# A change to a kernel

A Trainium2 kernel in Tile for eight cores. Each change is traced through the code before it is run; then its result is given, and at the end why.

## The inputs

From the reference program:

~~~python
kernel_name = 'mk_adaln_d1_jaxref_r8_4f4051'
~~~

The reference program's inputs, by name, type and shape, before any split over the cores:

~~~text
L0_attn_x: bfloat16 [4, 256, 256]
L0_attn_Wq: bfloat16 [256, 256]
L0_attn_bq: bfloat16 [256]
L0_attn_Wk: bfloat16 [256, 256]
L0_attn_bk: bfloat16 [256]
L0_attn_Wv: bfloat16 [256, 256]
L0_attn_bv: bfloat16 [256]
L0_attn_Wo: bfloat16 [256, 256]
L0_attn_bo: bfloat16 [256]
L0_ffn_w_router: bfloat16 [8, 256]
L0_ffn_wg: bfloat16 [8, 640, 256]
L0_ffn_wu: bfloat16 [8, 640, 256]
L0_ffn_wd: bfloat16 [8, 256, 640]
L0_ffn_sg: bfloat16 [2, 640, 256]
L0_ffn_su: bfloat16 [2, 640, 256]
L0_ffn_sd: bfloat16 [2, 256, 640]
L0_c: bfloat16 [4, 256]
L0_wmod: bfloat16 [256, 1536]
~~~

## The kernel

This version passes the check below.

~~~python
import math
from concourse import mybir, masks
import concourse.bass as bass
BF = mybir.dt.bfloat16
FH = mybir.dt.float16
F32 = mybir.dt.float32
AF = mybir.ActivationFunctionType
OP = mybir.AluOpType
AX = mybir.AxisListType
GROUPS = [list(range(8))]
ALL = ("core_a", "core_b", "hbm")
BIG = 1.0e9
WARM = 28
def input_shard_spec():
    return {
        "L0_attn_x": (("core_a", "core_b"), None, None),
        "L0_c": (("core_a", "core_b"), None),
        "L0_ffn_wg": (ALL, None, None),
        "L0_ffn_wu": (ALL, None, None),
        "L0_ffn_wd": (ALL, None, None),
        "L0_ffn_sg": ("core_a", ("core_b", "hbm"), None),
        "L0_ffn_su": ("core_a", ("core_b", "hbm"), None),
        "L0_ffn_sd": (None, ALL, None),
    }
class InOrder:
    pinned = True
    def __init__(self, tc, engine):
        self.tc, self.engine = tc, engine
    def __getattr__(self, name):
        call = getattr(self.engine, name)
        def ordered(*args, **kw):
            ins = call(*args, **kw)
            return self.tc.keep_in_program_order(ins) if InOrder.pinned else ins
        return ordered
def kernel(tc, ins, outs):
    nc = tc.nc
    pe, act, dve = (InOrder(tc, e) for e in (nc.tensor, nc.scalar, nc.vector))
    out = outs[0]
    x_d = ins["L0_attn_x"]
    with (
        tc.sbuf_pool(name="sb", bufs=1) as sb,
        tc.sbuf_pool(name="rot", bufs=2) as rot,
        tc.sbuf_pool(name="act3", bufs=4) as act3,
        tc.psum_pool(name="pS", bufs=3) as pS,
        tc.psum_pool(name="pX", bufs=1) as pX,
        tc.psum_pool(name="pP", bufs=2) as pP,
        tc.psum_pool(name="pM", bufs=1) as pM,
        tc.psum_pool(name="pW", bufs=1) as pW,
    ):
        def S(shape, dt=BF, name=None):
            return sb.tile(shape, dt, name=name)
        xt = S([128, 2, 256], name="xt")
        cT = S([128, 2], name="cT")
        wmod = S([128, 2, 1536], name="wmod")
        wm_d = ins["L0_wmod"].rearrange("(k p) n -> p k n", p=128)
        wn = {k: S([128, 2, 256], name="n" + k) for k in ("Wk", "Wq", "Wv", "Wo")}
        bcb = S([128, 2, 2], name="bcb")
        bco = S([128, 2], name="bco")
        brow = {k: S([1, 256], name="r" + k) for k in ("bv",)}
        sgn = S([80, 2, 256], name="sgn")
        sun = S([80, 2, 256], name="sun")
        sdn = S([64, 640], name="sdn")
        wgn = S([128, 5, 256], name="wgn")
        wun = S([128, 5, 256], name="wun")
        wdn = S([128, 2, 640], name="wdn")
        wrn = S([8, 256], name="wrn")
        def load_w(k):
            nc.sync.dma_start(out=wn[k][:], in_=ins["L0_attn_" + k].rearrange("(o p) c -> p o c", p=128))
        nc.scalar.dma_start(out=cT[:], in_=ins["L0_c"][0].rearrange("(k p) -> p k", p=128))
        nc.sync.dma_start(out=xt[:], in_=x_d[0].rearrange("(b p) f -> p b f", p=128))
        load_w("Wk")
        load_w("Wq")
        nc.sync.dma_start(out=wmod[:, :, 0:512], in_=wm_d[:, :, 0:512])
        load_w("Wv")
        nc.sync.dma_start(out=sgn[:], in_=ins["L0_ffn_sg"][0].rearrange("(n p) c -> p n c", p=80))
        nc.sync.dma_start(out=sun[:], in_=ins["L0_ffn_su"][0].rearrange("(n p) c -> p n c", p=80))
        nc.sync.dma_start(out=sdn[:], in_=ins["L0_ffn_sd"].rearrange("j h i -> (j h) i"))
        nc.sync.dma_start(out=brow["bv"][:], in_=ins["L0_attn_bv"].rearrange("(o h) -> o h", o=1))
        nc.sync.dma_start(out=wgn[:], in_=ins["L0_ffn_wg"][0].rearrange("(m p) c -> p m c", p=128))
        nc.sync.dma_start(out=wun[:], in_=ins["L0_ffn_wu"][0].rearrange("(m p) c -> p m c", p=128))
        nc.sync.dma_start(out=wdn[:], in_=ins["L0_ffn_wd"][0].rearrange("(o p) i -> p o i", p=128))
        nc.sync.dma_start(out=wmod[:, :, 512:1536], in_=wm_d[:, :, 512:1536])
        load_w("Wo")
        nc.sync.dma_start(out=bco[:], in_=ins["L0_attn_bo"].rearrange("(g p) -> p g", p=128))
        nc.sync.dma_start(out=wrn[:], in_=ins["L0_ffn_w_router"][:, :])
        zeros = S([128, 512], name="zeros")
        ones = S([1, 128], name="ones")
        nhalf = S([128, 2], F32, name="nhalf")
        warm = S([1, 1], F32, name="warm")
        dve.memset(ones[:], 1.0)
        dve.memset(zeros[:], 0.0)
        dve.memset(nhalf[:], -0.5)
        ebase = S([128, 8], F32, name="ebase")
        dve.memset(ebase[:], math.e)
        act.activation(warm[:], ones[:, 0:1], AF.Exp)
        identf = S([128, 128], F32, name="identf")
        ident = S([128, 128], name="ident")
        identh = S([128, 128], FH, name="identh")
        masks.make_identity(nc, identf[:])
        par_v = nc.vector.partition_id() % 2
        par_g = nc.gpsimd.partition_id() % 2
        srcS = S([128, 4, 128], name="srcS")
        maskS = S([128, 2, 128], name="maskS")
        nc.gpsimd.memset(srcS[:, 1, :], BIG)
        for i, sg_ in ((0, -1), (2, 1), (3, -1)):
            nc.gpsimd.affine_select(out=srcS[:, i, :], in_=zeros[:, 0:128], compare_op=OP.is_ge, fill=BIG, base=0,
                                    pattern=[[sg_, 128]], channel_multiplier=-sg_)
        def pm_tile():
            return pM.tile([128, 512], F32, name="pm")
        def pw_tile(dt=F32):
            return pW.tile([128, 512 if dt == F32 else 1024], dt, name="pw")
        count = {"ps": 0}
        def ps_tile(dt=F32):
            count["ps"] += 1
            pool = pX if count["ps"] % 4 == 0 and "fill" not in count else pS
            return pool.tile([128, 512 if dt == F32 else 1024], dt, name="ps")
        def pp_tile(dt=F32):
            return pP.tile([128, 512], dt, name="pp")
        def pp_tile_b(dt=BF):
            return pP.tile([128, 1024], dt, name="pp")
        def tps(dst_ps, src, np_in):
            pe.transpose(dst_ps, src, ident[0:np_in, 0:np_in])
        po = pm_tile()
        def fill(n, cols=128):
            for i in range(n):
                pe.matmul(po[:, 384:384 + cols], lhsT=zeros[:, 0:128], rhs=zeros[:, 0:cols], start=True, stop=True)
        fill(WARM)
        par_pe = nc.tensor.partition_id() % 2
        sc1 = S([128, 2], F32, name="sc1")
        scf = S([128, 2], F32, name="scf")
        scT = S([128, 2, 2], name="scT")
        modT = S([128, 10], F32, name="modT")
        st = S([128, 2, 6], F32, name="st")
        mv = S([128, 2, 2], F32, name="mv")
        rs = S([128, 2], F32, name="rs")
        xn = S([128, 2, 256], F32, name="xn")
        dve.tensor_scalar(sc1[:], cT[:], -1.0, 87.0, op0=OP.mult, op1=OP.min)
        act.activation(sc1[:], sc1[:], AF.Exp)
        for i, k in ((0, "bk"), (1, "bq")):
            act.dma_start(out=bcb[:, i, :], in_=ins["L0_attn_" + k].rearrange("(g p) -> p g", p=128))
        dve.bn_stats(st[:, 0, :], xt[:, 0, :])
        dve.bn_stats(st[:, 1, :], xt[:, 1, :])
        dve.tensor_scalar(sc1[:], sc1[:], 1.0, None, op0=OP.add)
        dve.bn_aggr(mv[:, 0, :], st[:, 0, :])
        dve.bn_aggr(mv[:, 1, :], st[:, 1, :])
        dve.reciprocal(sc1[:], sc1[:])
        dve.tensor_scalar(rs[:], mv[:, :, 1:2].rearrange("p b o -> p (b o)"), 1e-5, None, op0=OP.add)
        tc.keep_in_program_order(nc.gpsimd.tensor_tensor(rs[:], rs[:], nhalf[:], op=OP.pow))
        nc.gpsimd.tensor_copy(maskS[:], srcS[:, bass.ds(par_g * 2, 2), :])
        dve.tensor_copy(ident[:], identf[:])
        dve.tensor_tensor(scf[:], cT[:], sc1[:], op=OP.mult)
        dve.tensor_copy(identh[:], identf[:])
        dve.tensor_copy(scT[:, :, 0], scf[:])
        dve.tensor_tensor(scT[:, :, 1], scf[:], scT[:, :, 0], op=OP.subtract)
        evm = S([128, 2], F32, name="evm")
        for t in range(2):
            dve.tensor_reduce(evm[:, t:t + 1], identf[:].rearrange("p (a t d) -> p t a d", t=2, d=16)[:, t],
                              axis=AX.XY, op=OP.add)
        dve.tensor_scalar(evm[:], evm[:], -0.25, None, op0=OP.mult)
        def mod_cols(base, pm, n_cols=4):
            for n in range(n_cols):
                for k in range(2):
                    for s in range(2):
                        pe.matmul(pm[:, n:n + 1], lhsT=wmod[:, k, base + n * 128:base + (n + 1) * 128],
                                  rhs=scT[:, k, s:s + 1], start=(k == 0 and s == 0), stop=(k == 1 and s == 1))
        def mod_evac(half, pm):
            dve.tensor_copy(modT[:, 4 * half:4 * half + 2], pm[:, 0:2])
            dve.tensor_scalar(modT[:, 4 * half + 2:4 * half + 4], pm[:, 2:4], 1.0, None, op0=OP.add)
        wT = {}
        def attn_weight(k, copy, pw):
            attn_weight_mm(k, pw)
            attn_weight_copy(k, copy, pw)
        def attn_weight_mm(k, pw):
            wT[k] = S([128, 2, 256], name="t" + k)
            for c in range(2):
                for o in range(2):
                    tps(pw[:, c * 256 + o * 128:c * 256 + (o + 1) * 128], wn[k][:, o, c * 128:(c + 1) * 128], 128)
        def attn_weight_copy(k, copy, pw):
            copy(wT[k][:].rearrange("p c o -> p (c o)"), pw[:, 0:512])
        attn_weight("Wk", act.copy, ps_tile(BF))
        attn_weight("Wq", act.copy, ps_tile(BF))
        mod_cols(0, po[:, 272:276])
        ph = [pp_tile() for c in range(2)]
        for b in range(2):
            dve.tensor_scalar(xn[:, b, :], xt[:, b, :], mv[:, b, 0:1], rs[:, b:b + 1], op0=OP.subtract, op1=OP.mult)
        mod_evac(0, po[:, 272:276])
        for b in range(2):
            for c in (1, 0):
                pe.transpose(ph[c][:, b * 128:(b + 1) * 128], xn[:, b, c * 128:(c + 1) * 128], identf[:])
        hf = S([128, 2, 256], F32, name="hf")
        hT = S([128, 2, 2, 256], name="hT")
        def hi_part(c):
            act.activation(hT[:, 0, c, :], ph[c][:, 0:256], AF.Identity, bias=modT[:, c:c + 1], scale=modT[:, 2 + c:3 + c])
        def f32_part(c):
            dve.tensor_scalar(hf[:, c, :], ph[c][:, 0:256], modT[:, 2 + c:3 + c], modT[:, c:c + 1], op0=OP.mult, op1=OP.add)
        def lo_part(c):
            dve.tensor_tensor(hT[:, 1, c, :], hf[:, c, :], hT[:, 0, c, :], op=OP.subtract)
        bcol = S([128, 2, 2], F32, name="bcol")
        dve.tensor_copy(bcol[:], bcb[:])
        hi_part(1)
        f32_part(0)
        hi_part(0)
        f32_part(1)
        lo_part(1)
        lo_part(0)
        pwv = ps_tile(BF)
        attn_weight_mm("Wv", pwv)
        sgT = S([128, 2, 8, 160], name="sgT")
        suT = S([128, 2, 8, 160], name="suT")
        sdT = S([128, 10, 8, 32], name="sdT")
        sgm = S([128, 2, 160], name="sgm")
        sum_ = S([128, 2, 160], name="sum_")
        sdm = S([128, 10, 32], name="sdm")
        def shared_weights():
            pw = pw_tile(BF)
            for i, src in enumerate((sgn, sun)):
                for c in range(2):
                    for n in range(2):
                        o = i * 320 + c * 160 + n * 80
                        tps(pw[:, o:o + 80], src[:, n, c * 128:(c + 1) * 128], 80)
            for m in range(5):
                tps(pw[:, 640 + m * 64:640 + (m + 1) * 64], sdn[:, m * 128:(m + 1) * 128], 64)
            return pw
        def shared_gather(pw):
            act.copy(sgm[:].rearrange("p c i -> p (c i)"), pw[:, 0:320])
            act.copy(sum_[:].rearrange("p c i -> p (c i)"), pw[:, 320:640])
        def shared_bcast(pw):
            act.copy(sdm[:].rearrange("p (j m) h -> p m j h", j=2),
                     pw[:, 640:960].rearrange("p (m j h) -> p m j h", m=5, j=2))
            with tc.collective(replica_groups=GROUPS, shared_outs=[sgT[:], suT[:], sdT[:]], sems=1, stream="w") as cc:
                inc = 0
                for dst, src in ((sgT, sgm), (suT, sum_), (sdT, sdm)):
                    inc += cc.remote_dma_broadcast_einops(dst[:], src[:], remote_sem=cc.sems[0], repeat="R p c i -> S p c R i")
                cc.wait_inc(cc.sems[0], inc, acquire=[sgT[:], suT[:], sdT[:]])
        wall = [S([128, 8, 768], name=f"wall{m}") for m in range(5)]
        wmine = [S([128, 768], name=f"wmine{m}") for m in range(5)]
        pieces = {}
        def piece_mm(m, pool):
            pw = pieces[m] = pool(BF)
            for i, src in enumerate((wgn, wun)):
                for c in range(2):
                    tps(pw[:, i * 256 + c * 128:i * 256 + (c + 1) * 128], src[:, m, c * 128:(c + 1) * 128], 128)
            for o in range(2):
                tps(pw[:, 512 + o * 128:512 + (o + 1) * 128], wdn[:, o, m * 128:(m + 1) * 128], 128)
        def piece(m, copy, pool=pw_tile):
            piece_mm(m, pool)
            piece_send(m, copy)
        def piece_send(m, copy):
            copy(wmine[m][:], pieces[m][:, 0:768])
            with tc.collective(replica_groups=GROUPS, shared_outs=[wall[m][:]], sems=1, stream=f"e{m}") as cc:
                inc = cc.remote_dma_broadcast_einops(wall[m][:], wmine[m][:], remote_sem=cc.sems[0], repeat="R p f -> S p R f")
                cc.wait_inc(cc.sems[0], inc, acquire=[wall[m][:]])
        pw_shared = shared_weights()
        shared_gather(pw_shared)
        KT = S([128, 2, 256], F32, name="KT")
        QT = S([128, 2, 2, 128], F32, name="QT")
        Va = S([128, 2, 16, 33], FH, name="Va")
        nc.gpsimd.memset(Va[:, :, :, 16:17], 1.0)
        HL = [(0, 1), (0, 0), (1, 1), (1, 0)]
        pk, pq = {}, {}
        def k_mm(g, i):
            s, c = HL[i]
            pe.matmul(pk[g][:, 0:256], lhsT=wT["Wk"][:, c, g * 128:(g + 1) * 128],
                      rhs=hT[:, s, c, :], start=(i == 0), stop=(i == 3))
        def q_mm(g, i):
            s, c = HL[i]
            pe.matmul(pq[g][:, 0:128], lhsT=wT["Wq"][:, c, g * 128:(g + 1) * 128],
                      rhs=hT[:, s, c, bass.ds(par_pe * 128, 128)], start=(i == 0), stop=(i == 3))
        def v_mm(b, i):
            s, c = HL[i]
            pe.matmul(pv[b], lhsT=hT[:, s, c, b * 128:(b + 1) * 128], rhs=wT["Wv"][:, c, :], start=False, stop=(b == 1 and i == 3))
        def qk_evac(g):
            act.activation(KT[:, g, :], pk[g][:, 0:256], AF.Identity, bias=bcol[:, 0, g:g + 1])
            for t in range(2):
                dve.tensor_scalar(QT[:, g, t, :], pq[g][:, 0:128], bcol[:, 1, g:g + 1], evm[:, t:t + 1],
                                  op0=OP.add, op1=OP.mult)
        pk[0], pq[0], pk[1] = ps_tile(), ps_tile(), pp_tile()
        for i in range(4):
            k_mm(0, i)
            q_mm(0, i)
        shared_bcast(pw_shared)
        attn_weight_copy("Wv", dve.tensor_copy, pwv)
        qk_evac(0)
        pq[1] = pw_tile()
        for i in range(4):
            k_mm(1, i)
            q_mm(1, i)
        qk_evac(1)
        gb = S([128, 256], F32, name="gb")
        gtmp = S([128, 256], F32, name="gtmp")
        gpos = S([128, 256], F32, name="gpos")
        scB = S([128, 2, 2, 128], name="scB")
        nc.gpsimd.tensor_copy(scB[:], scT[:].unsqueeze(3).to_broadcast([128, 2, 2, 128]))
        bob = S([128, 2, 128], name="bob")
        wrf = S([8, 256], F32, name="wrf")
        def gates_mm(pg):
            for k in range(2):
                for s in range(2):
                    pe.matmul(pg[:, 0:256], lhsT=scB[:, k, s, :], rhs=wmod[:, k, 1280:1536],
                              start=(k == 0 and s == 0), stop=(k == 1 and s == 1))
        def clamp_a():
            dve.tensor_scalar(gpos[:], gtmp[:], 0.0, None, op0=OP.is_ge)
            dve.tensor_scalar(gb[:], gtmp[:], -0.25, None, op0=OP.min)
        def clamp_b():
            dve.tensor_scalar(gtmp[:], gtmp[:], 0.25, None, op0=OP.max)
        def clamp_c():
            dve.copy_predicated(gb[:], gpos[:].bitcast(mybir.dt.uint32), gtmp[:])
        gac = S([128, 3, 2], F32, name="gac")
        dgf = S([128, 2, 128], F32, name="dgf")
        dg = S([128, 2, 2, 128], name="dg")
        def gate_weights():
            g = modT[:, 8:10]
            pl = InOrder(tc, nc.gpsimd)
            pl.tensor_scalar(gac[:, 0, :], g, 0.0, None, op0=OP.is_ge)
            pl.tensor_scalar(gac[:, 1, :], g, -0.25, None, op0=OP.min)
            pl.tensor_scalar(gac[:, 2, :], g, 0.25, None, op0=OP.max)
            pl.tensor_tensor(gac[:, 2, :], gac[:, 2, :], gac[:, 1, :], op=OP.subtract)
            pl.tensor_tensor(gac[:, 2, :], gac[:, 2, :], gac[:, 0, :], op=OP.mult)
            pl.tensor_tensor(gac[:, 1, :], gac[:, 2, :], gac[:, 1, :], op=OP.add)
            for o in range(2):
                pl.tensor_scalar(dgf[:, o, :], identf[:], gac[:, 1, o:o + 1], None, op0=OP.mult)
            pl.tensor_copy(dg[:, 0], dgf[:])
            pl.tensor_tensor(dg[:, 1], dgf[:], dg[:, 0], op=OP.subtract)
            pl.tensor_copy(wrf[:], wrn[:])
            pl.tensor_copy(bob[:], bco[:].unsqueeze(2).to_broadcast([128, 2, 128]))
        wog = S([128, 2, 2, 256], name="wog")
        def wo_mm(pwo):
            for c in range(2):
                for o in range(2):
                    for s in range(2):
                        pe.matmul(pwo[:, c * 256 + o * 128:c * 256 + (o + 1) * 128], lhsT=wn["Wo"][:, o, c * 128:(c + 1) * 128],
                                  rhs=dg[:, s, o, :], start=(s == 0), stop=(s == 1))
        def wo_hi(pwo):
            act.copy(wog[:, 0].rearrange("p c o -> p (c o)"), pwo[:, 0:512])
        def wo_lo(pwo):
            dve.tensor_tensor(wog[:, 1].rearrange("p c o -> p (c o)"), pwo[:, 0:512], wog[:, 0].rearrange("p c o -> p (c o)"), op=OP.subtract)
        pss = {}
        def scores(units):
            for u in units:
                pss[u] = ps_tile()
            for t in range(2):
                for u in units:
                    g, j = u // 4, u % 4
                    pe.matmul(pss[u][:, t * 256:(t + 1) * 256], lhsT=QT[32 * j:32 * j + 32, g, t, :],
                              rhs=KT[32 * j:32 * j + 32, g, :], start=True, stop=True, tile_position=(32 * j, 0))
        scores((0, 1, 2, 3))
        pvt = pp_tile()
        pv = [pvt[:, b * 256:(b + 1) * 256] for b in range(2)]
        for b in range(2):
            pe.matmul(pv[b], lhsT=ones[:], rhs=brow["bv"][:], start=(b == 0), stop=False)
        for b in range(2):
            for i in range(4):
                v_mm(b, i)
        nm = S([128, 8, 2], F32, name="nm")
        P = S([128, 8, 2, 256], FH, name="P")
        PT = S([128, 8, 2, 2, 128], FH, name="PT")
        nS = S([128, 4, 2, 256], F32, name="nS")
        def row_max(u):
            for t in range(2):
                dve.tensor_tensor_reduce(out=nS[:, u % 4, t, :], in0=maskS[:].rearrange("p b k -> p (b k)"),
                                         in1=pss[u][:, t * 256:(t + 1) * 256], scale=1.0, scalar=3.0e38, op0=OP.add, op1=OP.min,
                                         accum_out=nm[:, u, t:t + 1])
        def exps(u):
            for t in range(2):
                act.activation(P[:, u, t, :], nS[:, u % 4, t, :], AF.Exp, bias=nm[:, u, t:t + 1], scale=-1.0)
        pts = {}
        def p_transpose(u):
            pts[u] = pp_tile(FH)
            for t in range(2):
                for b in range(2):
                    pe.transpose(pts[u][:, t * 256 + b * 128:t * 256 + (b + 1) * 128], P[:, u, t, b * 128:(b + 1) * 128], identh[:])
        def p_copy(u, copy):
            copy(PT[:, u].rearrange("p t b q -> p (t b q)"), pts[u][:])
        def values(u):
            for t in range(2):
                h = 2 * u + t
                for b in range(2):
                    pe.matmul(po[:, h * 17:(h + 1) * 17], lhsT=PT[:, u, t, b, :], rhs=Va[:, b, h, 0:17], start=(b == 0), stop=False)
                    pe.matmul(po[:, h * 17:h * 17 + 16], lhsT=PT[:, u, t, b, :], rhs=Va[:, b, h, 17:33], start=False, stop=(b == 1))
        def v_lo(b):
            dve.tensor_tensor(Va[:, b, :, 17:33], pv[b].rearrange("p (h d) -> p h d", d=16), Va[:, b, :, 0:16], op=OP.subtract)
        def v_hi(b):
            act.copy(Va[:, b, :, 0:16], pv[b].rearrange("p (h d) -> p h d", d=16))
        row_max(0)
        exps(0)
        v_hi(0)
        v_hi(1)
        row_max(1)
        exps(1)
        p_transpose(0)
        mod_cols(512, po[:, 280:286], 6)
        row_max(2)
        exps(2)
        dve.tensor_copy(modT[:, 8:10], po[:, 280:282])
        mod_evac(1, po[:, 282:286])
        gate_weights()
        v_lo(0)
        v_lo(1)
        piece(0, act.copy)
        scores((4, 5))
        p_copy(0, dve.tensor_copy)
        row_max(3)
        exps(3)
        p_transpose(1)
        p_copy(1, dve.tensor_copy)
        p_transpose(2)
        values(0)
        scores((6, 7))
        row_max(4)
        exps(4)
        p_copy(2, dve.tensor_copy)
        fill(2)
        p_transpose(3)
        values(1)
        row_max(5)
        exps(5)
        pwo = ps_tile()
        wo_mm(pwo)
        p_copy(3, dve.tensor_copy)
        p_transpose(4)
        wo_hi(pwo)
        values(2)
        row_max(6)
        exps(6)
        piece_mm(1, pw_tile)
        p_copy(4, dve.tensor_copy)
        p_transpose(5)
        values(3)
        pg = ps_tile()
        gates_mm(pg)
        wrT = S([128, 2, 8], F32, name="wrT")
        for c in range(2):
            pe.transpose(pg[:, 256 + c * 8:256 + (c + 1) * 8], wrf[:, c * 128:(c + 1) * 128], identf[0:8, 0:8])
        row_max(7)
        exps(7)
        piece_send(1, act.copy)
        act.activation(warm[:], ones[:, 0:1], AF.Silu)
        act.copy(gtmp[:], pg[:, 0:256])
        act.copy(wrT[:].rearrange("p c e -> p (c e)"), pg[:, 256:272])
        pf = pX.tile([128, 512], F32, name="ps")
        count["fill"] = 1
        def fill2(n):
            for i in range(n):
                pe.matmul(pf[:, 0:128], lhsT=hT[:, 0, 0, 0:128], rhs=hT[:, 0, 1, 0:128], start=True, stop=True)
        p_copy(5, dve.tensor_copy)
        values(4)
        fill2(3)
        values(5)
        p_transpose(6)
        p_copy(6, dve.tensor_copy)
        p_transpose(7)
        p_copy(7, dve.tensor_copy)
        wo_lo(pwo)
        values(6)
        fill2(3)
        values(7)
        px = ps_tile()
        pe.matmul(px[:, 0:256], lhsT=ident[:], rhs=xt[:, bass.ds(par_pe, 1), :].rearrange("p o f -> p (o f)"), start=True, stop=False)
        for s in range(2):
            for o in range(2):
                pe.matmul(px[:, o * 128:(o + 1) * 128], lhsT=bob[:, o, :], rhs=dg[:, s, o, :], start=False, stop=False)
        piece_mm(2, pp_tile_b)
        fill2(2)
        ob = S([128, 256], F32, name="ob")
        rcp = S([128, 16], F32, name="rcp")
        pov = po[:, 0:272].rearrange("p (h d) -> p h d", d=17)
        dve.reciprocal(rcp[:], pov[:, :, 16:17].rearrange("p h o -> p (h o)"))
        dve.tensor_tensor(ob[:].rearrange("p (h d) -> p h d", d=16), pov[:, :, 0:16],
                          rcp[:].unsqueeze(2).to_broadcast([128, 16, 16]), op=OP.mult)
        oT = S([128, 2, 2, 128], name="oT")
        pot = ps_tile()
        for c in range(2):
            pe.transpose(pot[:, c * 128:(c + 1) * 128], ob[:, c * 128:(c + 1) * 128], identf[:])
        fill2(9)
        act.copy(oT[:, 0].rearrange("p c q -> p (c q)"), pot[:, 0:256])
        dve.tensor_tensor(oT[:, 1].rearrange("p c q -> p (c q)"), pot[:, 0:256], oT[:, 0].rearrange("p c q -> p (c q)"), op=OP.subtract)
        for i, (s, w, c) in enumerate(((0, 0, 0), (0, 0, 1), (0, 1, 0), (0, 1, 1), (1, 0, 0), (1, 0, 1))):
            pe.matmul(px[:, 0:256], lhsT=oT[:, s, c, :], rhs=wog[:, w, c, :], start=False, stop=(i == 5))
        piece_send(2, act.copy)
        x1p = px[:, 0:256]
        x1 = S([128, 256], F32, name="x1")
        st2 = S([128, 6], F32, name="st2")
        mv2 = S([128, 2], F32, name="mv2")
        rs2 = S([128, 1], F32, name="rs2")
        dve.bn_stats(st2[:], x1p)
        dve.bn_aggr(mv2[:], st2[:])
        dve.tensor_scalar(rs2[:], mv2[:, 1:2], 1e-5, None, op0=OP.add)
        tc.keep_in_program_order(nc.gpsimd.tensor_tensor(rs2[:], rs2[:], nhalf[:, 0:1], op=OP.pow))
        clamp_a()
        fill2(4)
        piece_mm(3, pp_tile_b)
        fill2(8)
        piece_mm(4, pw_tile)
        fill2(9)
        xn2 = S([128, 256], F32, name="xn2")
        dve.tensor_scalar(xn2[:], x1p, mv2[:, 0:1], rs2[:], op0=OP.subtract, op1=OP.mult)
        clamp_b()
        h2b = S([128, 2, 128], name="h2b")
        h2f = S([128, 2, 128], F32, name="h2f")
        ph2 = [ps_tile() for c in range(2)]
        for c in range(2):
            pe.transpose(ph2[c][:, 0:128], xn2[:, c * 128:(c + 1) * 128], identf[:])
        fill2(8)
        act.activation(h2b[:, 0, :], ph2[0][:, 0:128], AF.Identity, bias=modT[:, 4:5], scale=modT[:, 6:7])
        dve.tensor_scalar(h2b[:, 1, :], ph2[1][:, 0:128], modT[:, 7:8], modT[:, 5:6], op0=OP.mult, op1=OP.add)
        act.activation(h2f[:, 0, :], ph2[0][:, 0:128], AF.Identity, bias=modT[:, 4:5], scale=modT[:, 6:7])
        dve.tensor_scalar(h2f[:, 1, :], ph2[1][:, 0:128], modT[:, 7:8], modT[:, 5:6], op0=OP.mult, op1=OP.add)
        clamp_c()
        piece_send(3, act.copy)
        sgf = sgT[:].rearrange("p c r i -> p c (r i)")
        suf = suT[:].rearrange("p c r i -> p c (r i)")
        sdf = sdT[:].rearrange("p m r h -> p m (r h)")
        prl = pp_tile()
        ysh = pm_tile()
        accs = {"s": ysh[:, 0:256]}
        opened, left = set(), {}
        def bank_of(e):
            return "s" if e == "s" else (e // 2 if e < 6 else e)
        def chunk(e, m):
            if e == "s":
                return ([sgf[:, c, m * 128:(m + 1) * 128] for c in range(2)], [suf[:, c, m * 128:(m + 1) * 128] for c in range(2)], sdf[:, m, :])
            return ([wall[m][:, e, c * 128:(c + 1) * 128] for c in range(2)],
                    [wall[m][:, e, 256 + c * 128:256 + (c + 1) * 128] for c in range(2)], wall[m][:, e, 512:768])
        seq = [("s", m) for m in range(10)] + [(e, m) for m in range(3) for e in range(6)]
        seq += [(e + i, m) for e in (0, 2, 4) for m in (3, 4) for i in range(2)] + [(e, m) for e in (6, 7) for m in range(5)]
        groups = [seq[i:i + 2] for i in range(0, len(seq) - 2, 2)] + [seq[-2:-1], seq[-1:]]
        for e, m in seq:
            left[bank_of(e)] = left.get(bank_of(e), 0) + 1
        pgu, acts = {}, {}
        def gate_up(k):
            pgu[k] = pS.tile([128, 512], F32, name="ps")
            for i, (e, m) in enumerate(groups[k]):
                for c in range(2):
                    pe.matmul(pgu[k][:, i * 128:(i + 1) * 128], lhsT=chunk(e, m)[0][c], rhs=h2b[:, c, :], start=(c == 0), stop=(c == 1))
            for i, (e, m) in enumerate(groups[k]):
                for c in range(2):
                    pe.matmul(pgu[k][:, 256 + i * 128:256 + (i + 1) * 128], lhsT=chunk(e, m)[1][c], rhs=h2b[:, c, :], start=(c == 0), stop=(c == 1))
        def glu(k):
            n = len(groups[k]) * 128
            gs = rot.tile([128, 256], BF, name="gs")
            acts[k] = act3.tile([128, 256], BF, name="act")
            act.activation(gs[:, 0:n], pgu[k][:, 0:n], AF.Silu)
            dve.tensor_tensor(acts[k][:, 0:n], gs[:, 0:n], pgu[k][:, 256:256 + n], op=OP.mult)
        def down(k):
            done = []
            for i, (e, m) in enumerate(groups[k]):
                if e not in accs:
                    if e == 0:
                        t = pX.tile([128, 512], F32, name="ps")
                        accs[0], accs[1] = t[:, 0:256], t[:, 256:512]
                    elif e < 6:
                        t = pp_tile()
                        accs[e], accs[e + 1] = t[:, 0:256], t[:, 256:512]
                    else:
                        accs[e] = (pm_tile() if e == 6 else pw_tile())[:, 0:256]
                b = bank_of(e)
                left[b] -= 1
                pe.matmul(accs[e], lhsT=acts[k][:, i * 128:(i + 1) * 128], rhs=chunk(e, m)[2], start=(b not in opened), stop=(left[b] == 0))
                opened.add(b)
                if left[b] == 0:
                    done.append(b)
            return done
        sc = S([128, 8], F32, name="sc")
        top = S([128, 8], F32, name="top")
        rep = S([128, 8], F32, name="rep")
        dn = S([128, 1], F32, name="dn")
        comb = S([128, 8], F32, name="comb")
        t2 = S([128, 256], F32, name="t2")
        rgb = S([128, 256], F32, name="rgb")
        acc = S([128, 256], F32, name="acc")
        ofin = S([128, 256], name="ofin")
        def router1():
            for c in range(2):
                pe.matmul(prl[:, 0:8], lhsT=h2f[:, c, :], rhs=wrT[:, c, :], start=(c == 0), stop=(c == 1))
            dve.tensor_scalar(sc[:], prl[:, 0:8], -1.0, 87.0, op0=OP.mult, op1=OP.min)
            tc.keep_in_program_order(nc.gpsimd.tensor_tensor(sc[:], ebase[:], sc[:], op=OP.pow))
        def router2():
            dve.tensor_scalar(sc[:], sc[:], 1.0, None, op0=OP.add)
            dve.reciprocal(sc[:], sc[:])
            dve.max(top[:], sc[:])
        def router3():
            dve.tensor_tensor(dn[:], top[:, 0:1], top[:, 1:2], op=OP.add)
            dve.memset(top[:, 2:8], -5.0)
            dve.reciprocal(dn[:], dn[:])
        def router4():
            dve.match_replace(rep[:], top[:], sc[:], -1.0)
            dve.tensor_scalar(rep[:], rep[:], 0.0, None, op0=OP.is_lt)
            dve.scalar_tensor_tensor(comb[:], sc[:], dn[:], rep[:], op0=OP.mult, op1=OP.mult)
        def combine(b):
            if b == "s":
                dve.tensor_tensor(acc[:], accs["s"], rgb[:], op=OP.add)
                return
            for e in ((2 * b, 2 * b + 1) if b < 3 else (b,)):
                queue.append(e)
        def combine_one():
            e = queue.pop(0)
            dve.scalar_tensor_tensor(acc[:], accs[e], comb[:, e:e + 1], acc[:], op0=OP.mult, op1=OP.add)
        def recip(i):
            dve.reciprocal(rgb[:, i * 64:(i + 1) * 64], gb[:, i * 64:(i + 1) * 64])
        queue = []
        side = {0: router1, 1: lambda: recip(0), 2: lambda: recip(1), 3: lambda: recip(2), 4: lambda: recip(3),
                5: lambda: dve.tensor_tensor(rgb[:], x1[:], rgb[:], op=OP.mult), 7: router2, 8: router3, 9: router4}
        for k in range(len(groups) + 2):
            if k < len(groups):
                gate_up(k)
                if queue:
                    combine_one()
                glu(k)
            if k in side:
                side[k]()
            if k == 0:
                act.copy(x1[:], x1p)
            if k == 3:
                piece_send(4, act.copy)
            if k >= 2:
                for b in down(k - 2):
                    combine(b)
        while queue:
            combine_one()
        dve.tensor_tensor(ofin[:], acc[:], gb[:], op=OP.mult)
        oall = S([128, 8, 256], name="oall")
        outv = out.rearrange("b s f -> (b s) f").rearrange("(r p) f -> p r f", p=128)
        halves = [(oall[i * 64:(i + 1) * 64], slice(i * 64, (i + 1) * 64)) for i in range(2)]
        for i, (o, sl) in enumerate(halves):
            with tc.collective(replica_groups=GROUPS, shared_outs=[o], sems=1, stream=f"o{i}") as cc:
                inc = cc.remote_dma_broadcast_einops(o, ofin[sl], remote_sem=cc.sems[0], repeat="R p f -> S p R f")
                cc.wait_inc(cc.sems[0], inc, acquire=[o])
            nc.sync.dma_start(out=outv[sl], in_=o)
~~~

## The check

Each version is built for the chip and then run in the instruction-level simulator with its race detector on. The run must end, and the outputs must be finite and agree with the reference within bounds. A version can fail by a data race, a semaphore race, a deadlock, NaN or inf, wrong values, a read of memory that it has not written, or a refusal by the build. The simulator fills memory that was never written with NaN and refuses most reads of bytes that still belong to an earlier tile. Tile gives a tile its slot at its first write; tiles of one tag take their slots in the order in which the code first writes them, while other ready work may be reordered; a deadlock over slots is found when the kernel is built.

## Change 1, to the kernel above

~~~diff
--- before.py
+++ after.py
@@ -10,7 +10,7 @@
 GROUPS = [list(range(8))]
 ALL = ("core_a", "core_b", "hbm")
 BIG = 1.0e9
-WARM = 28
+WARM = 33
 def input_shard_spec():
     return {
         "L0_attn_x": (("core_a", "core_b"), None, None),
@@ -196,13 +196,13 @@
         def lo_part(c):
             dve.tensor_tensor(hT[:, 1, c, :], hf[:, c, :], hT[:, 0, c, :], op=OP.subtract)
         bcol = S([128, 2, 2], F32, name="bcol")
-        dve.tensor_copy(bcol[:], bcb[:])
         hi_part(1)
         f32_part(0)
         hi_part(0)
         f32_part(1)
         lo_part(1)
         lo_part(0)
+        dve.tensor_copy(bcol[:], bcb[:])
         pwv = ps_tile(BF)
         attn_weight_mm("Wv", pwv)
         sgT = S([128, 2, 8, 160], name="sgT")
@@ -336,13 +336,13 @@
             dve.tensor_tensor(wog[:, 1].rearrange("p c o -> p (c o)"), pwo[:, 0:512], wog[:, 0].rearrange("p c o -> p (c o)"), op=OP.subtract)
         pss = {}
         def scores(units):
-            for u in units:
-                pss[u] = ps_tile()
             for t in range(2):
                 for u in units:
                     g, j = u // 4, u % 4
-                    pe.matmul(pss[u][:, t * 256:(t + 1) * 256], lhsT=QT[32 * j:32 * j + 32, g, t, :],
-                              rhs=KT[32 * j:32 * j + 32, g, :], start=True, stop=True, tile_position=(32 * j, 0))
+                    if u % 2 == 0:
+                        pss[u // 2, t] = ps_tile()
+                    pe.matmul(pss[u // 2, t][:, (u % 2) * 256:(u % 2 + 1) * 256], lhsT=QT[32 * j:32 * j + 32, g, t, :],
+                              rhs=KT[32 * j:32 * j + 32, g, :], start=(u % 2 == 0), stop=(u % 2 == 1), tile_position=(32 * j, 0))
         scores((0, 1, 2, 3))
         pvt = pp_tile()
         pv = [pvt[:, b * 256:(b + 1) * 256] for b in range(2)]
@@ -355,14 +355,12 @@
         P = S([128, 8, 2, 256], FH, name="P")
         PT = S([128, 8, 2, 2, 128], FH, name="PT")
         nS = S([128, 4, 2, 256], F32, name="nS")
-        def row_max(u):
-            for t in range(2):
-                dve.tensor_tensor_reduce(out=nS[:, u % 4, t, :], in0=maskS[:].rearrange("p b k -> p (b k)"),
-                                         in1=pss[u][:, t * 256:(t + 1) * 256], scale=1.0, scalar=3.0e38, op0=OP.add, op1=OP.min,
-                                         accum_out=nm[:, u, t:t + 1])
-        def exps(u):
-            for t in range(2):
-                act.activation(P[:, u, t, :], nS[:, u % 4, t, :], AF.Exp, bias=nm[:, u, t:t + 1], scale=-1.0)
+        def row_max(u, t):
+            dve.tensor_tensor_reduce(out=nS[:, u % 4, t, :], in0=maskS[:].rearrange("p b k -> p (b k)"),
+                                     in1=pss[u // 2, t][:, (u % 2) * 256:(u % 2 + 1) * 256], scale=1.0, scalar=3.0e38, op0=OP.add, op1=OP.min,
+                                     accum_out=nm[:, u, t:t + 1])
+        def exps(u, t):
+            act.activation(P[:, u, t, :], nS[:, u % 4, t, :], AF.Exp, bias=nm[:, u, t:t + 1], scale=-1.0)
         pts = {}
         def p_transpose(u):
             pts[u] = pp_tile(FH)
@@ -381,16 +379,22 @@
             dve.tensor_tensor(Va[:, b, :, 17:33], pv[b].rearrange("p (h d) -> p h d", d=16), Va[:, b, :, 0:16], op=OP.subtract)
         def v_hi(b):
             act.copy(Va[:, b, :, 0:16], pv[b].rearrange("p (h d) -> p h d", d=16))
-        row_max(0)
-        exps(0)
+        def soft(u, t):
+            row_max(u, t)
+            exps(u, t)
+        pf = None
+        def fill2(n):
+            for i in range(n):
+                pe.matmul(pf[:, 0:128], lhsT=hT[:, 0, 0, 0:128], rhs=hT[:, 0, 1, 0:128], start=True, stop=True)
+        soft(0, 0)
+        soft(1, 0)
+        soft(0, 1)
         v_hi(0)
         v_hi(1)
-        row_max(1)
-        exps(1)
         p_transpose(0)
         mod_cols(512, po[:, 280:286], 6)
-        row_max(2)
-        exps(2)
+        soft(1, 1)
+        soft(2, 0)
         dve.tensor_copy(modT[:, 8:10], po[:, 280:282])
         mod_evac(1, po[:, 282:286])
         gate_weights()
@@ -399,55 +403,46 @@
         piece(0, act.copy)
         scores((4, 5))
         p_copy(0, dve.tensor_copy)
-        row_max(3)
-        exps(3)
+        soft(3, 0)
         p_transpose(1)
+        soft(2, 1)
+        soft(3, 1)
         p_copy(1, dve.tensor_copy)
         p_transpose(2)
         values(0)
         scores((6, 7))
-        row_max(4)
-        exps(4)
+        soft(4, 0)
+        soft(5, 0)
         p_copy(2, dve.tensor_copy)
         fill(2)
         p_transpose(3)
         values(1)
-        row_max(5)
-        exps(5)
+        soft(4, 1)
+        soft(5, 1)
         pwo = ps_tile()
         wo_mm(pwo)
         p_copy(3, dve.tensor_copy)
         p_transpose(4)
         wo_hi(pwo)
         values(2)
-        row_max(6)
-        exps(6)
-        piece_mm(1, pw_tile)
+        soft(6, 0)
+        soft(7, 0)
         p_copy(4, dve.tensor_copy)
         p_transpose(5)
+        piece_mm(1, pw_tile)
         values(3)
-        pg = ps_tile()
-        gates_mm(pg)
-        wrT = S([128, 2, 8], F32, name="wrT")
-        for c in range(2):
-            pe.transpose(pg[:, 256 + c * 8:256 + (c + 1) * 8], wrf[:, c * 128:(c + 1) * 128], identf[0:8, 0:8])
-        row_max(7)
-        exps(7)
+        soft(6, 1)
+        soft(7, 1)
         piece_send(1, act.copy)
         act.activation(warm[:], ones[:, 0:1], AF.Silu)
-        act.copy(gtmp[:], pg[:, 0:256])
-        act.copy(wrT[:].rearrange("p c e -> p (c e)"), pg[:, 256:272])
         pf = pX.tile([128, 512], F32, name="ps")
         count["fill"] = 1
-        def fill2(n):
-            for i in range(n):
-                pe.matmul(pf[:, 0:128], lhsT=hT[:, 0, 0, 0:128], rhs=hT[:, 0, 1, 0:128], start=True, stop=True)
         p_copy(5, dve.tensor_copy)
         values(4)
         fill2(3)
-        values(5)
         p_transpose(6)
         p_copy(6, dve.tensor_copy)
+        values(5)
         p_transpose(7)
         p_copy(7, dve.tensor_copy)
         wo_lo(pwo)
@@ -471,11 +466,17 @@
         pot = ps_tile()
         for c in range(2):
             pe.transpose(pot[:, c * 128:(c + 1) * 128], ob[:, c * 128:(c + 1) * 128], identf[:])
-        fill2(9)
+        pg = ps_tile()
+        gates_mm(pg)
+        wrT = S([128, 2, 8], F32, name="wrT")
+        for c in range(2):
+            pe.transpose(pg[:, 256 + c * 8:256 + (c + 1) * 8], wrf[:, c * 128:(c + 1) * 128], identf[0:8, 0:8])
         act.copy(oT[:, 0].rearrange("p c q -> p (c q)"), pot[:, 0:256])
         dve.tensor_tensor(oT[:, 1].rearrange("p c q -> p (c q)"), pot[:, 0:256], oT[:, 0].rearrange("p c q -> p (c q)"), op=OP.subtract)
         for i, (s, w, c) in enumerate(((0, 0, 0), (0, 0, 1), (0, 1, 0), (0, 1, 1), (1, 0, 0), (1, 0, 1))):
             pe.matmul(px[:, 0:256], lhsT=oT[:, s, c, :], rhs=wog[:, w, c, :], start=False, stop=(i == 5))
+        act.copy(gtmp[:], pg[:, 0:256])
+        act.copy(wrT[:].rearrange("p c e -> p (c e)"), pg[:, 256:272])
         piece_send(2, act.copy)
         x1p = px[:, 0:256]
         x1 = S([128, 256], F32, name="x1")
@@ -485,6 +486,7 @@
         dve.bn_stats(st2[:], x1p)
         dve.bn_aggr(mv2[:], st2[:])
         dve.tensor_scalar(rs2[:], mv2[:, 1:2], 1e-5, None, op0=OP.add)
+        act.copy(x1[:], x1p)
         tc.keep_in_program_order(nc.gpsimd.tensor_tensor(rs2[:], rs2[:], nhalf[:, 0:1], op=OP.pow))
         clamp_a()
         fill2(4)
@@ -493,11 +495,11 @@
         piece_mm(4, pw_tile)
         fill2(9)
         xn2 = S([128, 256], F32, name="xn2")
-        dve.tensor_scalar(xn2[:], x1p, mv2[:, 0:1], rs2[:], op0=OP.subtract, op1=OP.mult)
+        dve.tensor_scalar(xn2[:], x1[:], mv2[:, 0:1], rs2[:], op0=OP.subtract, op1=OP.mult)
         clamp_b()
         h2b = S([128, 2, 128], name="h2b")
         h2f = S([128, 2, 128], F32, name="h2f")
-        ph2 = [ps_tile() for c in range(2)]
+        ph2 = [pm_tile(), pp_tile()]
         for c in range(2):
             pe.transpose(ph2[c][:, 0:128], xn2[:, c * 128:(c + 1) * 128], identf[:])
         fill2(8)
@@ -603,13 +605,11 @@
         for k in range(len(groups) + 2):
             if k < len(groups):
                 gate_up(k)
-                if queue:
+                if queue and k < len(groups) - 1:
                     combine_one()
                 glu(k)
             if k in side:
                 side[k]()
-            if k == 0:
-                act.copy(x1[:], x1p)
             if k == 3:
                 piece_send(4, act.copy)
             if k >= 2:
~~~

### Trace

1. Hunks in order.
- WARM 28→33: more dummy matmuls into `po[:, 384:512]`.
- `bcol` copy moves after `lo_part(0)`.
- `scores`: a `ps` tile is keyed by (u // 2, t) instead of u; it holds two units, with start on the even unit and stop on the odd.
- `row_max`/`exps` take (u, t) and read columns (u % 2) * 256.
- `soft` is added; `fill2` moves up with `pf = None`.
- The softmax sequence is reordered; `piece_mm(1)` moves after `p_transpose(5)`; `values(5)` moves after `p_copy(6)`.
- `gates_mm`, the `wrT` transposes and their two ACT copies move after the `pot` transposes.
- `act.copy(x1[:], x1p)` moves up, and `xn2` reads `x1`.
- `ph2` becomes one `pm` and one `pp` tile.
- The last loop trip no longer calls `combine_one`.

2. WARM and `bcol`. `po` columns 384–511 are never read, so five more fills only rewrite scratch. `bcol` is first read in `qk_evac(0)`, written later in the code than the moved copy, and `bcb` is filled by the two `act.dma_start` calls. Both close.

3. `scores((0,1,2,3))` by hand. Trip t=0: u=0 opens tile (0,0) and writes columns 0:256 with `tile_position=(0, 0)` and start=True. u=1 writes columns 256:512 of the same tile with `tile_position=(32, 0)` and start=False. u=2 opens (1,0) from row 64; u=3 writes it from row 96. At t=1, (0,1) and (1,1) are filled likewise. Each tile is [128, 512] fp32, which is 2 KiB, exactly one bank.

4. Are the values right if these matmuls run one after another? u=0's start clears the bits of the whole bank on all four quadrants. u=1 then finds its columns clear and overwrites them. The columns are disjoint, and nothing accumulates across units. The arithmetic closes.

5. Do the matmuls run one after another? u=0 occupies array rows 0–31, and u=1 occupies rows 32–63. The TensorE page of the Trainium skill says that matmuls in distinct row groups run concurrently, starting about 4 ns apart, while 256 columns take over 100 ns to stream. Their writes therefore overlap in time. Both target partitions 0–127 of one bank.

The PSUM page says different row tiles may not access one bank at the same time, that software must keep them apart, and that breaking this raises a collision at four or more fp32 columns per matmul. Here there are 256.

6. Does some line order u=0 before u=1? Both go through `pe`, whose `keep_in_program_order` gives issue order on one queue. Tile gives two TensorE instructions queue order only, and row tiles are the stated exception: the stated advice is to give each row tile its own PSUM tile. No semaphore is placed between them. Start-to-end order in the queue does not prevent overlap between row groups.

The earlier form had u=0..3 in four tiles, and a tile's second writer (t=1) came from the same row group, so its pairs did not meet this. In the new form (0,1), (2,3), (4,5) and (6,7) all meet it, at both t values. This stays open as a fault.

7. `ps` slots. The count gives (0,0)=6, (1,0)=7, (0,1)=8 in pX, (1,1)=9, (2,0)=10, (2,1)=11, (3,0)=12 in pX, (3,1)=13, `pwo`=14, `px`=15, `pot`=16, `pg`=17; the last three stay in pS because "fill" is set.

Tile 10 needs 6, read by `soft(0,0)` and `soft(1,0)`. Tile 11 needs 7, whose last reader `soft(3,0)` is written after `scores((4, 5))`. Could that cycle? `row_max(3,0)` follows `p_copy(0)` on VectorE, which needs only `p_transpose(0)`, earlier on PE than the scores. No cycle.

Tile 12 needs 8 (`soft(1,1)`), 13 needs 9 (`soft(3,1)`), 14 needs 10 (`soft(5,0)`), and 15 needs 11 (`soft(5,1)`): all are written before. `pot` needs 13, `pg` needs `pwo`, and `wo_lo(pwo)` precedes it. `pf` needs 12, whose last reader is `soft(7,0)`.

8. Softmax reorder. `p_transpose(0)` follows `soft(0,1)`; `p_transpose(2)` follows `soft(2,1)`; `p_transpose(5)` follows `soft(5,1)`; `p_transpose(7)` follows `soft(7,1)`. `soft(4,0)` overwrites `nS[:, 0, 0]`, read by `exps(0,0)`; Tile tracks that dependency. `pts[7]` takes the slot of `pts[5]`, copied earlier. `values(5)` still follows `p_copy(5)`.

9. Moved reads. `clamp_a` reads `gtmp` after the relocated `act.copy(gtmp[:], pg[:, 0:256])`. `router1` reads `wrT`, also written before. `wrf` comes from `gate_weights`. `fill2` reads `pf` when called, and the first call follows `pf = pX.tile(...)`. `x1` is written before `xn2` reads it; VectorE and ScalarE reads of the `px` bank are serialised by Tile's same-bank tracking.

10. `ph2`. `pm` has one slot, held by `po`; its last reads are `rcp` and `ob`, earlier. `ysh` is first written in `down(0)`, after `h2b` and `h2f` read `ph2[0]`. `ph2[1]` in pP needs piece 2's slot, released by `piece_send(2)`; `prl` then needs piece 3's, released by `piece_send(3)`. `accs[2]` takes `ph2[1]`'s slot, and `accs[4]` takes `prl`'s. No wait circles.

11. Tail. Skipping `combine_one` at the last trip leaves the entry in `queue`; `while queue:` drains it. Expert 6's `pm` slot waits only on `combine("s")`, which is immediate. Sums are complete.

12. Weighing. Slots, moved reads and arithmetic hold. The only fault found is two row tiles writing one PSUM bank with nothing but queue order between them, met first at u=0 and u=1 of the first scores call. The forecast is a PSUM bank conflict reported as a race; the remaining doubt is whether the detector models row-tile overlap, since in queue order the values come out right.

Verdict before the run: it fails with a data race (chance of passing: 33 in 100).

### Result

The version failed with a data race.

~~~text
concourse.bass_interp.WorkerRaceCondition: Worker process crashed during simulation: 2 (exit code 1), 3 (exit code 1), 4 (exit code 1), 5 (exit code 1), 6 (exit code 1), 7 (exit code 1), 8 (exit code 1)
Worker 2 raised bass_rust.PsumBankConflict: PSUM bank conflict (core 1): PE WRITE(ps_389) and the earlier PE WRITE(ps_389) both use PSUM bank 2, partitions 0-31, and nothing orders them: the earlier instruction is PE instruction #185 and engine PE is only synchronized with PE instructions through #168. PSUM collision: two Tensor Engine matmuls from different row tiles (stationary operands at SBUF partitions 0 and 32, tiling mode 32x128) write the same PSUM bank quadrant (partitions 0-127 and 0-127) without ordering. The PE array runs different row tiles of one tiling mode concurrently; on trn2 [cut]
Prior Instruction I-390 :  PE Matmult wait:S[Activation_88]>=10 out=[dt.float32@ps_389_set:[[512, 128], [1, 256]]] in=[dt.float32@KT_339_set:[[512, 32], [1, 256]], dt.float32@QT_340_set:[[512, 32], [1, 128]]] start_tensor_calc=True stop_tensor_calc=False tile_size=(32, 128) tile_position=(0, 0)  layer=timed_kernel
Current Instruction I-391 :  PE Matmult out=[dt.float32@ps_389_set+256:[[512, 128], [1, 256]]] in=[dt.float32@KT_339_set+16384:[[512, 32], [1, 256]], dt.float32@QT_340_set+16384:[[512, 32], [1, 128]]] start_tensor_calc=False stop_tensor_calc=True tile_size=(32, 128) tile_position=(32, 0)  update:S[PE_88]+=2 layer=timed_kernel
Prior Instruction Traceback:
File "kernel.py", line 346, in kernel
scores((0, 1, 2, 3))
File "kernel.py", line 344, in scores
pe.matmul(pss[u // 2, t][:, (u % 2) * 256:(u % 2 + 1) * 256], lhsT=QT[32 * j:32 * j + 32, g, t, :],
File "kernel.py", line 32, in ordered
ins = call(*args, **kw)
~~~

## Trying a fix

Step 6 of the trace found it: I-390 (u=0, `tile_position=(0, 0)`) and I-391 (u=1, `(32, 0)`) both write `ps_389`, bank 2. PE instruction #185 lies beyond the synchronized #168. One cure is to give each row tile its own PSUM tile; keying `pss` by unit separates every pair.

~~~diff
--- before.py
+++ after.py
@@ -337,11 +337,11 @@
         pss = {}
         def scores(units):
+            for u in units:
+                pss[u] = ps_tile()
             for t in range(2):
                 for u in units:
                     g, j = u // 4, u % 4
-                    if u % 2 == 0:
-                        pss[u // 2, t] = ps_tile()
-                    pe.matmul(pss[u // 2, t][:, (u % 2) * 256:(u % 2 + 1) * 256], lhsT=QT[32 * j:32 * j + 32, g, t, :],
-                              rhs=KT[32 * j:32 * j + 32, g, :], start=(u % 2 == 0), stop=(u % 2 == 1), tile_position=(32 * j, 0))
+                    pe.matmul(pss[u][:, t * 256:(t + 1) * 256], lhsT=QT[32 * j:32 * j + 32, g, t, :],
+                              rhs=KT[32 * j:32 * j + 32, g, :], start=True, stop=True, tile_position=(32 * j, 0))
         scores((0, 1, 2, 3))
         pvt = pp_tile()
@@ -358,5 +358,5 @@
         def row_max(u, t):
             dve.tensor_tensor_reduce(out=nS[:, u % 4, t, :], in0=maskS[:].rearrange("p b k -> p (b k)"),
-                                     in1=pss[u // 2, t][:, (u % 2) * 256:(u % 2 + 1) * 256], scale=1.0, scalar=3.0e38, op0=OP.add, op1=OP.min,
+                                     in1=pss[u][:, t * 256:(t + 1) * 256], scale=1.0, scalar=3.0e38, op0=OP.add, op1=OP.min,
                                      accum_out=nm[:, u, t:t + 1])
         def exps(u, t):
~~~

Each score bank now has one row tile; both `t` writes of a unit share it. The `soft(u, t)` schedule and all other moves stay. The tile count is unchanged: units 4 and 5 need units 0 and 1, read by `soft(0, 1)` and `soft(1, 1)`; units 6 and 7 need 2 and 3, read before `scores((6, 7))`. `pwo`, `px`, `pf` and `pot` likewise follow their readers. The risk left is a fault elsewhere in the moved tail that the race hid. Chance of passing: 90 in 100.

The patched version passed the check.

The clean run confirms that the race is gone and that none hid behind it. Keying `pss` by unit cures the fault and adds no wait between row tiles. It gives up the tile shared by two units at one `t`: `row_max(u, 0)` again waits for the t=1 write to its bank. The patch puts `scores` back as it was in the first kernel. The `soft` order and the other moves stay, so this run tested them together, without the packing, but none of them singly. The patched version was not run on a chip.

## Why change 1 failed

The deciding rule is in the PSUM page of the Trainium skill: different row tiles of one tiling mode may not write one bank quadrant unordered, and disjoint columns do not help. The kernel before the change was protected because both writers of a bank, t=0 and t=1 of one unit, came from one row tile.

A chip would be harmed: that page records error 1004 for such pairs at four or more fp32 columns per matmul, and here there are 256.

The trace in hindsight. Steps 5 and 6 decided it.

Step 7 gives a false reason: "the last three stay in pS because "fill" is set". The counts are `px`=15, `pot`=16 and `pg`=17. Only 16 is a multiple of 4, so only `pot` depends on that flag; the other two go to pS in any case. The placement itself is right. Step 1 is loose twice: only `row_max` reads columns (u % 2) * 256, while `exps` reads `nS`; and the trip that skips `combine_one` is that of the last group, `k = len(groups) - 1`, with two more loop trips after it. Neither slip bears on the fault.

Step 12 doubted whether the detector models row-tile overlap; the message settles that it does. The failing version was built and reached the simulator, so step 7's conclusion that no slot wait circles is borne out for it. The patched version ran to the end with the moved reads, the `ph2` tiles and the tail as the change wrote them, which supports steps 9 to 11.

To carry over. When a change packs matmul outputs into shared PSUM tiles, compare the row tile (`tile_position`, or the operands' start partitions) of all writers of each bank quadrant. Where it differs within one tiling mode, disjoint columns and PE queue order are not enough: give each row tile its own PSUM tile, or order the writes with a wait or an explicit drain.
